# First layernorm statistics: the last batch pair moves from VectorE to ScalarE

A Trainium2 kernel in raw Bass, reviewed for correctness before it was run.

## The reference

~~~python
import numpy as np
import jax
import jax.numpy as jnp
def _softmax(x, axis=-1):
    return jax.nn.softmax(x, axis=axis)
def _gelu(x):
    return jax.nn.gelu(x, approximate=True)
def _silu(x):
    return jax.nn.silu(x)
def _sigmoid(x):
    return jax.nn.sigmoid(x)
def _layernorm(x, axis=-1, eps=1e-05):
    m = jnp.mean(x, axis=axis, keepdims=True)
    v = jnp.var(x, axis=axis, keepdims=True)
    return (x - m) / jnp.sqrt(v + eps)
def _scatter_add(tgt, idx, src, axis=0):
    return tgt.at[idx].add(src)
def _segment_sum(src, seg, n):
    return jax.ops.segment_sum(src, seg, n)
kernel_name = 'mk_recurrent_d1_jaxref_r8_d90832'
def setup_inputs(seed: int=0):
    np.random.seed(seed)
    _w = jnp.asarray
    def _L0_attn_setup():
        import jax, jax.numpy as jnp
        import numpy as np
        HID = 128
        RATIO = 4
        SELECT_K = 64
        WINDOW = 32
        N_HEADS = 16
        SCALE = 1.0 / np.sqrt(HID // N_HEADS)
        def _adjust(t, L):
            cur = t.shape[1]
            if cur < L:
                return jnp.pad(t, ((0, 0), (0, L - cur), (0, 0)))
            return t[:, :L]
        def _attend(x, Wq, bq, Wk, bk, Wv, bv):
            q = x @ Wq + bq
            k = x @ Wk + bk
            v = x @ Wv + bv
            s = jnp.einsum('...qd,...kd->...qk', q, k) * SCALE
            p = jax.nn.softmax(s, axis=-1)
            return jnp.einsum('...qk,...kd->...qd', p, v)
        key = jax.random.key(seed)
        ks = jax.random.split(key, 12)
        std = 0.02
        d = {'hidden_states': jax.random.normal(ks[0], (4, 512, HID), jnp.float32), 'Wq': jax.random.normal(ks[1], (HID, HID), jnp.float32) * std, 'bq': jnp.zeros((HID,), jnp.float32), 'Wk': jax.random.normal(ks[2], (HID, HID), jnp.float32) * std, 'bk': jnp.zeros((HID,), jnp.float32), 'Wv': jax.random.normal(ks[3], (HID, HID), jnp.float32) * std, 'bv': jnp.zeros((HID,), jnp.float32), 'Wo': jax.random.normal(ks[4], (3 * HID, HID), jnp.float32) * std, 'bo': jnp.zeros((HID,), jnp.float32), 'Wg': jax.random.normal(ks[5], (HID, 3), jnp.float32) * std, 'bg': jnp.zeros((3,), jnp.float32), 'Wc': jax.random.normal(ks[6], (RATIO * HID, HID), jnp.float32) * std, 'bc': jnp.zeros((HID,), jnp.float32), 'Ws': jax.random.normal(ks[7], (HID, 1), jnp.float32) * std, 'bs': jnp.zeros((1,), jnp.float32)}
        return d
    _L0_attn_in = _L0_attn_setup()
    def _L0_ffn_setup():
        import jax, jax.numpy as jnp
        import numpy as np
        HEADS = 8
        DIM = 128
        DIM_KEY = 64
        NUM_KEYS = 32
        TOPK = 16
        key = jax.random.key(seed)
        k1, k2, k3, k4, k5 = jax.random.split(key, 5)
        b, n = (4, 256)
        x = jax.random.normal(k1, (b, n, DIM), dtype=jnp.float32)
        Wq = jax.random.normal(k2, (2 * HEADS * DIM_KEY, DIM), dtype=jnp.float32) * 0.02
        keys = jax.random.normal(k3, (HEADS, NUM_KEYS, 2, DIM_KEY), dtype=jnp.float32)
        W_down = jax.random.normal(k4, (8192, DIM), dtype=jnp.float32)
        W_up = jax.random.normal(k5, (8192, DIM), dtype=jnp.float32)
        return {'x': x, 'Wq': Wq, 'keys': keys, 'W_down': W_down, 'W_up': W_up}
    _L0_ffn_in = _L0_ffn_setup()
    _d = {'L0_attn_hidden_states': _L0_attn_in['hidden_states'], 'L0_attn_Wq': _L0_attn_in['Wq'], 'L0_attn_bq': _L0_attn_in['bq'], 'L0_attn_Wk': _L0_attn_in['Wk'], 'L0_attn_bk': _L0_attn_in['bk'], 'L0_attn_Wv': _L0_attn_in['Wv'], 'L0_attn_bv': _L0_attn_in['bv'], 'L0_attn_Wo': _L0_attn_in['Wo'], 'L0_attn_bo': _L0_attn_in['bo'], 'L0_attn_Wg': _L0_attn_in['Wg'], 'L0_attn_bg': _L0_attn_in['bg'], 'L0_attn_Wc': _L0_attn_in['Wc'], 'L0_attn_bc': _L0_attn_in['bc'], 'L0_attn_Ws': _L0_attn_in['Ws'], 'L0_attn_bs': _L0_attn_in['bs'], 'L0_ffn_Wq': _L0_ffn_in['Wq'], 'L0_ffn_keys': _L0_ffn_in['keys'], 'L0_ffn_W_down': _L0_ffn_in['W_down'], 'L0_ffn_W_up': _L0_ffn_in['W_up']}
    _x0 = _d['L0_attn_hidden_states']
    _d['L0_attn_hidden_states'] = jax.random.normal(jax.random.fold_in(jax.random.key(seed), 1), (8, 512, 128), dtype=_x0.dtype)
    del _x0
    return _d
def reference(L0_attn_hidden_states, L0_attn_Wq, L0_attn_bq, L0_attn_Wk, L0_attn_bk, L0_attn_Wv, L0_attn_bv, L0_attn_Wo, L0_attn_bo, L0_attn_Wg, L0_attn_bg, L0_attn_Wc, L0_attn_bc, L0_attn_Ws, L0_attn_bs, L0_ffn_Wq, L0_ffn_keys, L0_ffn_W_down, L0_ffn_W_up):
    def _L0_attn_ref(hidden_states, Wq, bq, Wk, bk, Wv, bv, Wo, bo, Wg, bg, Wc, bc, Ws, bs):
        import jax, jax.numpy as jnp
        import numpy as np
        HID = 128
        RATIO = 4
        SELECT_K = 64
        WINDOW = 32
        N_HEADS = 16
        SCALE = 1.0 / np.sqrt(HID // N_HEADS)
        def _adjust(t, L):
            cur = t.shape[1]
            if cur < L:
                return jnp.pad(t, ((0, 0), (0, L - cur), (0, 0)))
            return t[:, :L]
        def _attend(x, Wq, bq, Wk, bk, Wv, bv):
            q = x @ Wq + bq
            k = x @ Wk + bk
            v = x @ Wv + bv
            s = jnp.einsum('...qd,...kd->...qk', q, k) * SCALE
            p = jax.nn.softmax(s, axis=-1)
            return jnp.einsum('...qk,...kd->...qd', p, v)
        B, L, H = hidden_states.shape
        gates = jax.nn.sigmoid(hidden_states @ Wg + bg)
        gates = gates / (gates.sum(-1, keepdims=True) + 1e-06)
        pad_c = -L % RATIO
        xc = jnp.pad(hidden_states, ((0, 0), (0, pad_c), (0, 0)))
        blocks = xc.reshape(B, -1, RATIO * H)
        compressed = blocks @ Wc + bc
        comp_out = _adjust(_attend(compressed, Wq, bq, Wk, bk, Wv, bv), L)
        k_eff = min(SELECT_K, L)
        scores = (hidden_states @ Ws + bs)[..., 0]
        _, idx = jax.lax.top_k(scores, k_eff)
        idx = jnp.sort(idx, axis=-1)
        selected = jnp.take_along_axis(hidden_states, idx[..., None], axis=1)
        sel_out = _adjust(_attend(selected, Wq, bq, Wk, bk, Wv, bv), L)
        W = min(WINDOW, L)
        pad_w = -L % W
        xw = jnp.pad(hidden_states, ((0, 0), (0, pad_w), (0, 0)))
        Lp = xw.shape[1]
        starts = np.arange(0, Lp - W + 1, W // 2)
        widx = starts[:, None] + np.arange(W)
        win = xw[:, widx]
        win_ctx = _attend(win, Wq, bq, Wk, bk, Wv, bv)
        win_out = _adjust(win_ctx.reshape(B, -1, H), L)
        combined = jnp.concatenate([comp_out * gates[..., 0:1], sel_out * gates[..., 1:2], win_out * gates[..., 2:3]], axis=-1)
        out = combined @ Wo + bo
        out = out * 0.5 + hidden_states * 0.5
        mu = out.mean(-1, keepdims=True)
        var = out.var(-1, keepdims=True)
        return (out - mu) * jax.lax.rsqrt(var + 1e-06)
    def _L0_ffn_ref(x, Wq, keys, W_down, W_up):
        import jax, jax.numpy as jnp
        import numpy as np
        HEADS = 8
        DIM = 128
        DIM_KEY = 64
        NUM_KEYS = 32
        TOPK = 16
        b, n, d = x.shape
        q = (x @ Wq.T).reshape(b, n, 2, HEADS, DIM_KEY).transpose(2, 0, 1, 3, 4)
        sim = jnp.einsum('pbnhd,hkpd->pbnhk', q, keys)
        sx, ix = jax.lax.top_k(sim[0], TOPK)
        sy, iy = jax.lax.top_k(sim[1], TOPK)
        all_scores = (sx[..., :, None] + sy[..., None, :]).reshape(b, n, HEADS, TOPK * TOPK)
        scores, pk_indices = jax.lax.top_k(all_scores, TOPK)
        wd = W_down[pk_indices]
        wu = W_up[pk_indices]
        h = jnp.einsum('bnd,bnhkd->bnhk', x, wd)
        h = jax.nn.gelu(h, approximate=False)
        h = h * jax.nn.softmax(scores, axis=-1)
        return jnp.einsum('bnhk,bnhkd->bnd', h, wu)
    x = L0_attn_hidden_states
    xn = _layernorm(x, axis=-1)
    s = _L0_attn_ref(xn, L0_attn_Wq, L0_attn_bq, L0_attn_Wk, L0_attn_bk, L0_attn_Wv, L0_attn_bv, L0_attn_Wo, L0_attn_bo, L0_attn_Wg, L0_attn_bg, L0_attn_Wc, L0_attn_bc, L0_attn_Ws, L0_attn_bs)
    g = _silu(_L0_ffn_ref(xn, L0_ffn_Wq, L0_ffn_keys, L0_ffn_W_down, L0_ffn_W_up))
    x = x + s * g
    return x
_drawn_inputs = setup_inputs
def setup_inputs(seed=0):
    import zlib
    import numpy as np
    out = dict(_drawn_inputs(seed))
    spreads = {'L0_attn_bq': (0.0, 0.8),
     'L0_attn_bk': (0.0, 0.8),
     'L0_attn_bv': (0.0, 0.8),
     'L0_attn_bo': (0.0, 0.1),
     'L0_attn_bg': (0.0, 0.8),
     'L0_attn_bc': (0.0, 0.8)}
    factors = {'L0_attn_Wq': 8.0,
     'L0_attn_Wk': 8.0,
     'L0_attn_Wv': 8.0,
     'L0_attn_Wo': 6.203,
     'L0_attn_Wg': 8.0,
     'L0_attn_Wc': 8.0,
     'L0_attn_Ws': 8.0}
    for name, (base, spread) in spreads.items():
        noise = np.random.default_rng([zlib.crc32(name.encode()), seed]).standard_normal(out[name].shape)
        drawn = base * np.exp(spread * noise) if base else spread * noise
        out[name] = jnp.asarray(drawn.astype(out[name].dtype))
    for name, factor in factors.items():
        out[name] = (out[name] * factor).astype(out[name].dtype)
    return out
~~~

## The kernel before

This version passed the check below.

Parts that the change does not touch are left out, as marked.

~~~python
from contextlib import ExitStack
import concourse.bass as bass
from concourse import mybir
from concourse.alu_op_type import AluOpType as ALU
F32 = mybir.dt.float32
ACT = mybir.ActivationFunctionType
AX_X = mybir.AxisListType.X
P = 128
RATIO = 4
SELECT_K = 64
WINDOW = 32
STEP_W = WINDOW // 2
N_HEADS = 16
COMP, SEL, WIN = range(3)
HEADS = 8
KEYS = 32
DKEY = 64
TOPK = 16
VECS = 2 * HEADS
ROW_LEN = [TOPK // (i + 1) for i in range(TOPK)]
CANDS = sum(ROW_LEN)
EARLY_LEN = [8 // (i + 1) for i in range(8)]
EARLY = sum(EARLY_LEN)
# ... lines 24 to 32 left out
RUNS = runs_of(ROW_LEN)
TAKEN = -1e30
NO_SCORE = -3.3e38
HALF_V = VECS // 2
HALF_H = HEADS // 2
def program(nc, x, wq, bq, wk, bk, wv, bv, wo, bo, wg, bg, wc, bc, ws, bs,
            ffn_wq, ffn_keys, ffn_down, ffn_up, out):
    B, L, D = x.shape
    assert D == P and L % P == 0 and B % 2 == 0
    TB = L // P
    TILES = B * TB
    BLOCKS = L // RATIO
    WPT = P // WINDOW
    WKEYS = STEP_W * (WPT - 1) + WINDOW
    WTOK = STEP_W * WPT * (TB - 1) + WKEYS
    CS = BLOCKS + SELECT_K
    LAST = 2
    SCALE = float((D // N_HEADS) ** -0.5)
    HK = HEADS * KEYS
    assert TB == 4 and BLOCKS == P and TB * WKEYS + CS <= 512 and 2 * HK <= 512
    ctx = ExitStack()
    with ctx:
        def sb(name, shape, dt=F32):
            return ctx.enter_context(nc.sbuf_tensor(name, shape, dt))
        def bank(name):
            return ctx.enter_context(nc.psum_tensor(name, [P, 512], F32))
        def sem(name):
            return ctx.enter_context(nc.semaphore(name))
# ... lines 61 to 124 left out
        pT_cs = sb("pT_cs", [P, 2, P])
        spare = sb("spare", [P, 2, TB, D])
        sum2, nmean2, sq2, var2, rstd2, nmr2 = (
            sb(n, [P, TB]) for n in ("sum2", "nmean2", "sq2", "var2", "rstd2", "nmr2"))
# ... lines 129 to 134 left out
        crest = sb("crest", [P, HEADS, CANDS])
        left = [sb(f"left{i}", [P, HEADS, CANDS]) for i in range(2)]
        best = [sb(f"best{i}", [P, HEADS, TOPK]) for i in range(2)]
        e_best = sb("e_best", [P, HEADS, TOPK])
        e_all = [sb(f"e_all{i}", [P, HEADS, CANDS]) for i in range(2)]
        e_left = [sb(f"e_left{i}", [P, HEADS, CANDS]) for i in range(2)]
        den = [sb(f"den{i}", [P, HEADS]) for i in range(2)]
        rden = [sb(f"rden{i}", [P, HEADS]) for i in range(2)]
        prob = sb("prob", [P, HEADS, CANDS])
        wgt = [sb(f"wgt{i}", [P, HEADS, CANDS]) for i in range(2)]
        wsum = sb("wsum", [P, LAST, CANDS])
        c_sb = sb("c_sb", [CANDS, L])
        actT = sb("actT", [CANDS, L])
        tanh_f = sb("tanh_f", [P, TB, D])
        tanh1_f = sb("tanh1_f", [P, TB, D])
        half_f = sb("half_f", [P, TB, D])
        y1 = sb("y1", [P, TB, D])
        y3 = sb("y3", [P, TB, D])
        y_sb = sb("y_sb", [P, TB, D])
        x_in = [sem(f"x_in{i}") for i in range(4)]
        keys_in, fwq_in, zw_in, down_in, w_late = (
            sem(n) for n in ("keys_in", "fwq_in", "zw_in", "down_in", "w_late"))
        FWQ_DMAS, ZW_DMAS, DOWN_DMAS, LATE_DMAS = 2, 2 + 4, len(RUNS), 9 + TB + 1 + len(RUNS)
        bqs_done = sem("bqs_done")
        consts = sem("consts")
        keysT_ready, keysT_out, fold_ready, sim_w_done, downT_ready, downT_out = (
            sem(n) for n in ("keysT_ready", "keysT_out", "fold_ready", "sim_w_done", "downT_ready", "downT_out"))
        stats1, mean1, norm1_ready, xn_done = (
            sem("stats1"), sem("mean1"), sem("norm1_ready"), [sem("xn_done_even"), sem("xn_done_odd")])
        pool_step = sem("pool_step")
        xt_full, xt_out, side_full, side_out = (sem(n) for n in ("xt_full", "xt_out", "side_full", "side_out"))
        zw_done, z_ready, z_done, gate_ready = (sem(n) for n in ("zw_done", "z_ready", "z_done", "gate_ready"))
        unit_full, unit_out = sem("unit_full"), sem("unit_out")
        sim_ready, sim_top8, sim_used, top_done = sem("sim_ready"), sem("sim_top8"), sem("sim_used"), sem("top_done")
        shift_done, early_ready, cand_ready = sem("shift_done"), sem("early_ready"), sem("cand_ready")
        best8, best8_out, best_done, left_done = sem("best8"), sem("best8_out"), sem("best_done"), sem("left_done")
        exp_done, den_done, rden_done = sem("exp_done"), sem("den_done"), sem("rden_done")
        exp_last, last_act, last_step, last_done = (sem(n) for n in ("exp_last", "last_act", "last_step", "last_done"))
        prob_done, wgt_done, head_sum, c_ready, c_out = (
            sem(n) for n in ("prob_done", "wgt_done", "head_sum", "c_ready", "c_out"))
        act_done, f_ready, tanh_done, f_out = sem("act_done"), sem("f_ready"), sem("tanh_done"), sem("f_out")
        sel_step, rank_out, rankT_ready, rankT_out, pick_done = (
            sem(n) for n in ("sel_step", "rank_out", "rankT_ready", "rankT_out", "pick_done"))
        gate_exp, gate_step, gate_sig, gate_inv = (sem(n) for n in ("gate_exp", "gate_step", "gate_sig", "gate_inv"))
        s_ready, max_done, p_exp, rinv_done, rgate_done, p_scaled = (
            sem(n) for n in ("s_ready", "max_done", "p_exp", "rinv_done", "rgate_done", "p_scaled"))
        out_ready, sums2, mean2, squares2, norm2_step, norm2_ready, s_done = (
            sem(n) for n in ("out_ready", "sums2", "mean2", "squares2", "norm2_step", "norm2_ready", "s_done"))
        y_step, y_free, y_done, y_stored = sem("y_step"), sem("y_free"), sem("y_done"), sem("y_stored")
        X_PARTS = [(0, 1), (1, 2), (2, 4), (4, B)]
        NORM_GROUPS = [(0, 1), (1, 2), (2, 4), (4, 6), (6, B)]
        POOL_NORMS = [1, 2, 4]
        ACT_NORMS = [3, 5, 6, 7]
        assert sorted([0] + POOL_NORMS + ACT_NORMS) == list(range(B))
        M_UNITS = 12
        (U_QW, U_KW, U_VW, U_COMP, U_SEL, U_SELT, U_QK, U_V,
         U_VWW, U_VWC, U_PTW, U_PTC) = range(M_UNITS)
        def m_unit(b, k):
            return M_UNITS * b + k
        x_v = x.rearrange("b (t p) d -> p (b t) d", p=P)
        out_v = out.rearrange("b (t p) d -> p (b t) d", p=P)
        CONSTS = 5 + WPT
        def wait_reg(eng, signal, value):
            eng.wait_ge(signal, value)
        def load_experts(eng, dst, src, signal):
            for i0, rows, length, at in RUNS:
                part = src[i0 * TOPK:(i0 + rows) * TOPK, :].rearrange("(i j) d -> i j d", j=TOPK)[:, 0:length, :]
                eng.dma_start(dst[at:at + rows * length, :], part).then_inc(signal, 16)
        block = ctx.enter_context(nc.Block())
        @block.sync
        def _(sp):
            for i, (b0, b1) in enumerate(X_PARTS):
                sp.dma_start(x_sb[:, TB * b0:TB * b1, :], x_v[:, TB * b0:TB * b1, :]).then_inc(x_in[i], 16)
            sp.dma_start(zw_sb[:, 0:1], ws[:, :]).then_inc(zw_in, 16)
            sp.dma_start(zw_sb[:, 1:4], wg[:, :]).then_inc(zw_in, 16)
            for k, src in enumerate([bs[0:1], bg[0:1], bg[1:2], bg[2:3]]):
                sp.dma_start(bz_sb[k * B:(k + 1) * B, :],
                             src.rearrange("(a n) -> a n", a=1).to_broadcast([B, 1])).then_inc(zw_in, 16)
            load_experts(sp, down_sb, ffn_down, down_in)
# ... lines 214 to 233 left out
            sp.wait_ge(y_done, B)
            sp.dma_start(out_v[:, TILES - TB:TILES - LAST, :], y_sb[:, 0:TB - LAST, :]).then_inc(y_stored, 16)
            sp.wait_ge(last_done, 1)
            sp.dma_start(out_v[:, TILES - LAST:TILES, :], y_sb[:, TB - LAST:TB, :]).then_inc(y_stored, 16)
            sp.wait_ge(y_stored, 16 * (B + 1))
        @block.gpsimd
        def _(pool):
            steps = [0]
            def step(ins):
                steps[0] += 1
                ins.then_inc(consts, 1)
                pool.wait_ge(consts, steps[0])
            nc.gpsimd.memset(zw_rows[:, :, :, :], 0.0)
            step(nc.gpsimd.memset(keysT[:, :, :, :], 0.0))
            step(nc.gpsimd.memset(ident[:, :], 0.0))
            step(nc.gpsimd.affine_select(out=ident[:, :], in_=ident[:, :], compare_op=ALU.not_equal, fill=1.0,
                                         base=0, pattern=[[-1, P]], channel_multiplier=1))
            nc.gpsimd.memset(neg_half[:, :], -0.5)
            nc.gpsimd.memset(ones_row[:, :], 1.0)
            nc.gpsimd.memset(zero_row[:, :], 0.0)
            nc.gpsimd.memset(rsum[:, :], 1.0)
            nc.gpsimd.memset(pT_cs[:, :, :], 0.0)
            step(nc.gpsimd.memset(win_mask[:, :, :], TAKEN))
            for w in range(WPT):
                step(nc.gpsimd.memset(win_mask[w * WINDOW:(w + 1) * WINDOW, :, w * STEP_W:w * STEP_W + WINDOW], 0.0))
            step(nc.gpsimd.iota(rank_row[:, :], pattern=[[1, SELECT_K]], base=1, channel_multiplier=0,
                                allow_small_or_imprecise_dtypes=True))
            for g, (b0, b1) in enumerate(NORM_GROUPS):
                pool.wait_ge(mean1, b1)
                t = slice(TB * b0, TB * b1)
                nc.gpsimd.tensor_scalar(var1[:, t], mv1[:, t, 1], 1e-5, None, ALU.add).then_inc(pool_step, 1)
                pool.wait_ge(pool_step, 3 * g + 1)
                nc.gpsimd.tensor_tensor(rstd1[:, t], var1[:, t], neg_half[:, t], ALU.pow).then_inc(pool_step, 1)
                pool.wait_ge(pool_step, 3 * g + 2)
                nc.gpsimd.tensor_tensor(prod1[:, t], mv1[:, t, 0], rstd1[:, t], ALU.mult).then_inc(pool_step, 1)
                pool.wait_ge(pool_step, 3 * g + 3)
                nc.gpsimd.tensor_scalar(nmr1[:, t], prod1[:, t], -1.0, None, ALU.mult).then_inc(norm1_ready, 1)
                pool.wait_ge(norm1_ready, g + 1)
                for b in range(b0, b1):
                    if b in POOL_NORMS:
                        for t in range(TB * b, TB * b + TB):
                            last = nc.gpsimd.tensor_scalar(xn_all[:, t, :], x_sb[:, t, :], rstd1[:, t:t + 1],
                                                           nmr1[:, t:t + 1], ALU.mult, ALU.add)
                        last.then_inc(xn_done[b % 2], 1)
            def build_cands(n, j, first):
                d = j % 2
                pool.wait_ge(top_done, 2 * n + 2)
                if not (first and n < 1):
                    pool.wait_ge(cand_ready, n)
                nc.gpsimd.tensor_tensor(shifted[:, :, :], top[d][:, :, :],
                                        top[d][:, :, 0:1].to_broadcast([P, VECS, TOPK]),
                                        ALU.subtract).then_inc(shift_done, 1)
                pool.wait_ge(shift_done, n + 1)
                if not (first and n < 2):
                    pool.wait_ge(left_done, 2 * n - 2)
                    pool.wait_ge(exp_done, n - 1)
                for dst, runs, done in ((early[d], runs_of(EARLY_LEN), early_ready), (cand[d], RUNS, cand_ready)):
                    for i0, rows, length, at in runs:
                        o = dst[:, :, at:at + rows * length].rearrange("p h (i j) -> p h i j", i=rows)
                        a = shifted[:, 0:HEADS, i0:i0 + rows].unsqueeze(3).to_broadcast([P, HEADS, rows, length])
                        c = shifted[:, HEADS:VECS, 0:length].unsqueeze(2).to_broadcast([P, HEADS, rows, length])
                        last = nc.gpsimd.tensor_tensor(o, a, c, ALU.add)
                    last.then_inc(done, 1)
            def weigh(n, j, first=False):
# ... lines 298 to 307 left out
                nc.gpsimd.tensor_tensor(wgt[d][:, :, :], prob[:, :, :],
                                        rden[d][:, :].unsqueeze(2).to_broadcast([P, HEADS, CANDS]),
                                        ALU.mult).then_inc(wgt_done, 1)
            def gelu_times_weights(b, t1=TB):
                pool.wait_ge(c_out, b + 1)
                nc.gpsimd.tensor_tensor(actT[:, 0:t1 * P], geluT[:, bass.ds(b * L, t1 * P)], c_sb[:, 0:t1 * P],
                                        ALU.mult).then_inc(act_done, 1)
            def sum_gates():
                pool.wait_ge(gate_exp, 1)
                nc.gpsimd.tensor_scalar(gexp1[:, :, :], gexp[:, :, :, :].rearrange("p g t b -> p g (t b)"), 1.0, None,
                                        ALU.add).then_inc(gate_step, 1)
                pool.wait_ge(gate_sig, 1)
                nc.gpsimd.tensor_tensor(gpair[:, :], gsig[:, 0, :], gsig[:, 1, :], ALU.add).then_inc(gate_step, 1)
                pool.wait_ge(gate_step, 2)
                nc.gpsimd.tensor_tensor(gall[:, :], gpair[:, :], gsig[:, 2, :], ALU.add).then_inc(gate_step, 1)
                pool.wait_ge(gate_step, 3)
                nc.gpsimd.tensor_scalar(gsum[:, :], gall[:, :], 1e-6, None, ALU.add).then_inc(gate_step, 1)
            def normalise_gates():
                pool.wait_ge(gate_inv, 1)
                nc.gpsimd.tensor_tensor(gates[:, :, :, :].rearrange("p g t b -> p g (t b)"), gsig[:, :, :],
                                        gnorm[:, :].unsqueeze(1).to_broadcast([P, 3, TILES]),
                                        ALU.mult).then_inc(gate_step, 1)
                pool.wait_ge(gate_step, 5)
            def scale_probs(b):
# ... lines 332 to 334 left out
                nc.gpsimd.tensor_tensor(rgate[:, TB:TB + 2], rinv[:, TB:TB + 2],
                                        gates[:, COMP:SEL + 1, 0, bass.ds(b, 1)].rearrange("p g a -> p (g a)"),
                                        ALU.mult).then_inc(rgate_done, 1)
                pool.wait_ge(rgate_done, b + 1)
                nc.gpsimd.tensor_tensor(p_win[:, :, :], p_win[:, :, :],
# ... lines 340 to 342 left out
                nc.gpsimd.tensor_tensor(p_cs[0:SELECT_K, BLOCKS:CS], p_cs[0:SELECT_K, BLOCKS:CS],
                                        rgate[0:SELECT_K, TB + 1:TB + 2].to_broadcast([SELECT_K, SELECT_K]),
                                        ALU.mult).then_inc(p_scaled, 1)
            def norm2(b):
                wait_reg(pool, squares2, b + 1)
                nc.gpsimd.tensor_scalar(var2[:, :], sq2[:, :], 1.0 / D, 4e-6, ALU.mult, ALU.add).then_inc(norm2_step, 1)
                pool.wait_ge(norm2_step, 2 * b + 1)
                nc.gpsimd.tensor_tensor(rstd2[:, :], var2[:, :], neg_half[:, 0:TB], ALU.pow).then_inc(norm2_step, 1)
                pool.wait_ge(norm2_step, 2 * b + 2)
                nc.gpsimd.tensor_tensor(nmr2[:, :], nmean2[:, :], rstd2[:, :], ALU.mult).then_inc(norm2_ready, 1)
            def finish_rows(b, t1=TB):
                t = slice(0, t1)
                pool.wait_ge(f_out, b + 1)
                nc.gpsimd.tensor_tensor(y1[:, t, :], tanh1_f[:, t, :], half_f[:, t, :], ALU.mult).then_inc(y_step, 1)
                pool.wait_ge(y_step, 2 * b + 1)
                pool.wait_ge(s_done, b + 1)
                nc.gpsimd.tensor_tensor(y3[:, t, :], y1[:, t, :], s_norm[:, t, :], ALU.mult).then_inc(y_step, 1)
                pool.wait_ge(y_step, 2 * b + 2)
                pool.wait_ge(y_free, b + 1)
                nc.gpsimd.tensor_tensor(y_sb[:, t, :], y3[:, t, :], x_sb[:, bass.ds(b * TB, t1), :],
                                        ALU.add).then_inc(y_done, 1)
            def body(b, first=False):
                for j in range(TB):
# ... lines 366 to 375 left out
                    if j == TB - 1 and not first:
                        finish_rows(b - 1)
                    if j == 2 and first:
                        sum_gates()
                    if j == TB - 1 and first:
                        normalise_gates()
                        scale_probs(b)
            body(0, first=True)
            for b in range(1, B):
                body(b)
            weigh(TILES - 2, 0)
            norm2(B - 1)
            gelu_times_weights(B - 1, TB - LAST)
            finish_rows(B - 1, TB - LAST)
        @block.scalar
        def _(act):
            act.dma_start(keys_sb[:, :, :], ffn_keys.rearrange("(t h) k s c -> (h k) t (s c)", t=2)).then_inc(keys_in, 16)
            for half in range(2):
                act.dma_start(fwq_sb[half * DKEY:(half + 1) * DKEY, :, :],
                              ffn_wq[bass.ts(half, HEADS * DKEY), :].rearrange("(h c) d -> c h d", h=HEADS)
                              ).then_inc(fwq_in, 16)
            def norm_rows(b):
                act.wait_ge(norm1_ready, 1 + [b0 <= b < b1 for b0, b1 in NORM_GROUPS].index(True))
                for t in range(TB * b, TB * b + TB):
                    last = nc.scalar.activation(xn_all[:, t, :], x_sb[:, t, :], ACT.Identity,
                                                bias=nmr1[:, t:t + 1], scale=rstd1[:, t:t + 1])
                last.then_inc(xn_done[b % 2], 1)
            for b in range(B):
                act.wait_ge(xt_full, b + 1)
                nc.scalar.activation(xT_all[:, bass.ts(b, L)], scratch[b % 2][:, :], ACT.Copy).then_inc(xt_out, 1)
                if b == 0:
                    act.wait_ge(consts, 1)
                    act.wait_ge(zw_in, 16 * ZW_DMAS)
                    for r in range(B):
                        last = nc.scalar.activation(zw_rows[:, r, :, r], zw_sb[:, :], ACT.Copy)
                    last.then_inc(zw_done, 1)
                if b + 2 in ACT_NORMS:
                    norm_rows(b + 2)
            act.wait_ge(z_ready, 1)
            nc.scalar.activation(z_sb[:, :], z_bank[0:4 * B, :], ACT.Identity, bias=bz_sb[:, 0:1]).then_inc(z_done, 1)
            act.wait_ge(downT_ready, 1)
            nc.scalar.activation(downT[:, :], c_bank[:, 0:CANDS], ACT.Copy).then_inc(downT_out, 1)
            for b in range(B):
                act.wait_ge(side_full, b + 1)
                nc.scalar.activation(geluT[:, bass.ts(b, L)], side_bank[b % 2][0:CANDS, :],
                                     ACT.Gelu).then_inc(side_out, 1)
            act.wait_ge(w_late, 16 * LATE_DMAS)
            nc.scalar.activation(bqs_sb[:, :], bq_sb[:, :], ACT.Copy, scale=SCALE).then_inc(bqs_done, 1)
            act.wait_ge(bqs_done, 1)
            act.wait_ge(gate_ready, 1)
            nc.scalar.activation(gexp[:, :, :, :],
                                 z_bank[:, 0:4 * TILES].rearrange("p (t g b) -> p g t b", g=4, b=B)[:, 1:4, :, :],
                                 ACT.Exp, scale=-1.0).then_inc(gate_exp, 1)
            def exps(n, j, first=False, last_tile=False):
                d = j % 2
                act.wait_ge(cand_ready, n + 1)
                if not (first and n < 2):
                    act.wait_ge(wgt_done, n - 1)
                nc.scalar.activation(e_all[d][:, :, :], cand[d][:, :, :], ACT.Exp)
                act.wait_ge(left_done, 2 * n + 2)
                nc.scalar.activation(e_left[d][:, :, :], left[d][:, :, :], ACT.Exp).then_inc(exp_done, 1)
                if not (first and n < 1):
                    act.wait_ge(den_done, n)
                if not (first and n < 2):
                    act.wait_ge(rden_done, n - 1)
                if last_tile:
                    nc.scalar.activation(e_best[:, :, :], best[d][:, :, :], ACT.Exp).then_inc(exp_last, 1)
                    return
                for h in range(HEADS):
                    last = nc.scalar.activation(e_best[:, h, :], best[d][:, h, :], ACT.Exp,
                                                accum_out=den[d][:, h:h + 1])
                last.then_inc(den_done, 1)
            def unit(b, k, outs):
                act.wait_ge(unit_full, m_unit(b, k) + 1)
                for dst, cols, bias, scale in outs:
                    src = scratch[k % 2][0:dst.shape[0], cols:cols + dst.shape[1]]
                    if bias is None:
                        last = nc.scalar.activation(dst, src, ACT.Copy)
                    else:
                        last = nc.scalar.activation(dst, src, ACT.Identity, bias=bias[:, 0:1], scale=scale)
                last.then_inc(unit_out, 1)
            def moments(b):
                act.wait_ge(out_ready, b + 1)
                for j in range(TB):
                    last = nc.scalar.activation(spare[:, 0, j, :], out_bank[:, bass.ts(j, D)], ACT.Identity,
                                                accum_out=sum2[:, j:j + 1])
                last.then_inc(sums2, 1)
                act.wait_ge(sums2, b + 1)
                nc.scalar.activation(nmean2[:, :], sum2[:, :], ACT.Copy, scale=-1.0 / D).then_inc(mean2, 1)
                act.wait_ge(mean2, b + 1)
                for j in range(TB):
                    last = nc.scalar.activation(spare[:, 1, j, :], out_bank[:, bass.ts(j, D)], ACT.Square,
                                                bias=nmean2[:, j:j + 1], accum_out=sq2[:, j:j + 1])
                last.then_inc(squares2, 1)
            def norm_attention(b):
                act.wait_ge(norm2_ready, b + 1)
                for j in range(TB):
                    last = nc.scalar.activation(s_norm[:, j, :], out_bank[:, bass.ts(j, D)], ACT.Identity,
                                                bias=nmr2[:, j:j + 1], scale=rstd2[:, j:j + 1])
                last.then_inc(s_done, 1)
            def weights_out(b, t1=TB):
                act.wait_ge(c_ready, TB * b + t1)
                nc.scalar.activation(c_sb[:, 0:t1 * P], c_bank[0:CANDS, 0:t1 * P], ACT.Copy).then_inc(c_out, 1)
            def silu_parts(b, t0=0, t1=TB):
                act.wait_ge(f_ready, b + (1 if t0 == 0 else 2))
                f_v = (f_bank if t0 == 0 else last_f)[:, :].rearrange("p (t d) -> p t d", t=TB)[:, t0:t1, :]
                nc.scalar.activation(tanh_f[:, t0:t1, :], f_v, ACT.Tanh, scale=0.5).then_inc(tanh_done, 1)
                half = nc.scalar.activation(half_f[:, t0:t1, :], f_v, ACT.Copy, scale=0.5)
                if t0 > 0:
                    half.then_inc(f_out, 1)
                    return
                act.wait_ge(tanh_done, b + 1)
                nc.scalar.activation(tanh1_f[:, t0:t1, :], tanh_f[:, t0:t1, :], ACT.Identity,
                                     bias=1.0).then_inc(f_out, 1)
            def body(b, first=False):
                for j in range(TB):
# ... lines 492 to 498 left out
                    if j == 0:
                        act.wait_ge(unit_full, m_unit(b, U_QW) + 1)
                        overlap = bass.AP(scratch[U_QW % 2], 0, [[512, P], [STEP_W, L // WINDOW], [1, WINDOW]])
                        nc.scalar.activation(qw[:, :].rearrange("p (w t) -> p w t", t=WINDOW), overlap, ACT.Identity,
                                             bias=bqs_sb[:, 0:1], scale=SCALE).then_inc(unit_out, 1)
                        unit(b, U_KW, [(kw[:, :], 0, bk_sb, 1.0)])
                        unit(b, U_VW, [(vw[:, :], 0, bv_sb, 1.0)])
                        unit(b, U_COMP, [(csT[:, 0:BLOCKS], 0, bc_sb, 1.0)])
                    if j == 1:
                        if first:
                            act.wait_ge(rankT_ready, 1)
                            nc.scalar.activation(rankT[:, :, :], f_bank[:, 0:TILES].rearrange("p (t b) -> p t b", b=B),
                                                 ACT.Copy).then_inc(rankT_out, 1)
# ... lines 512 to 524 left out
                    if j == (3 if first else 2):
                        act.wait_ge(max_done, b + 1)
                        for g in range(TB):
                            nc.scalar.activation(p_win[:, g, :], s_bank[:, bass.ts(g, WKEYS)], ACT.Exp,
                                                 bias=nmax[:, g:g + 1], accum_out=rsum[:, g:g + 1])
                        nc.scalar.activation(p_cs[:, 0:BLOCKS], s_bank[:, TB * WKEYS:TB * WKEYS + BLOCKS], ACT.Exp,
                                             bias=nmax[:, TB:TB + 1], accum_out=rsum[:, TB:TB + 1])
                        nc.scalar.activation(p_cs[0:SELECT_K, BLOCKS:CS],
                                             s_bank[0:SELECT_K, TB * WKEYS + BLOCKS:TB * WKEYS + CS], ACT.Exp,
                                             bias=nmax[0:SELECT_K, TB + 1:TB + 2],
                                             accum_out=rsum[0:SELECT_K, TB + 1:TB + 2]).then_inc(p_exp, 1)
                    if j == 3:
                        if not first:
                            silu_parts(b - 1)
                        unit(b, U_PTW, [(pT_win[0:WKEYS, :, :].rearrange("p t q -> p (t q)"), 0, None, 1.0)])
                        unit(b, U_PTC, [(pT_cs[:, 0, :], 0, None, 1.0),
                                        (pT_cs[0:SELECT_K, 1, 0:SELECT_K], P, None, 1.0)])
            body(0, first=True)
            for b in range(1, B):
                body(b)
            exps(TILES - 2, 0)
            moments(B - 1)
            exps(TILES - 1, 1, last_tile=True)
            weights_out(B - 1, TB - LAST)
            norm_attention(B - 1)
# ... lines 550 to 552 left out
        def _(dve):
            def stats_of(src, st, mv, counter, before, done):
                for j in range(TB):
                    last = nc.vector.bn_stats(st[:, j, :], src(j))
                last.then_inc(counter, 1)
                wait_reg(dve, counter, before + 1)
                for j in range(TB):
                    last = nc.vector.bn_aggr(mv[:, j, :], st[:, j, :])
                last.then_inc(done, 1)
            def row_stats(b):
                t = TB * b
                stats_of(lambda j: x_sb[:, t + j, :], st1[:, t:t + TB, :], mv1[:, t:t + TB, :], stats1, b, mean1)
            dve.wait_ge(x_in[0], 16)
            row_stats(0)
            dve.wait_ge(x_in[1], 16)
            row_stats(1)
            dve.wait_ge(consts, 1)
            dve.wait_ge(keysT_ready, 1)
            for half in range(2):
                c = slice(half * DKEY, (half + 1) * DKEY)
                last = nc.vector.tensor_copy(keysT[c, :, half, :], f_bank[c, 0:HK].rearrange("p (h k) -> p h k", k=KEYS))
            last.then_inc(keysT_out, 1)
            dve.wait_ge(norm1_ready, 1)
            for t in range(TB):
                last = nc.vector.tensor_scalar(xn_all[:, t, :], x_sb[:, t, :], rstd1[:, t:t + 1],
                                               nmr1[:, t:t + 1], ALU.mult, ALU.add)
            last.then_inc(xn_done[0], 1)
            for b in range(2, B):
                if b == 4:
                    dve.wait_ge(fold_ready, 1)
                    nc.vector.tensor_copy(sim_w[:, :].rearrange("p (s h k) -> p h s k", s=2, h=HEADS),
                                          sim_bank[1][:, :].rearrange("p (h s k) -> p h s k", s=2, h=HEADS)
                                          ).then_inc(sim_w_done, 1)
                for i, (b0, b1) in enumerate(X_PARTS):
                    if b == b0:
                        dve.wait_ge(x_in[i], 16)
                row_stats(b)
            def invert_sums(n, j, first):
                d = j % 2
                wait_reg(dve, den_done, n + 1)
                if not (first and n < 2):
                    dve.wait_ge(wgt_done, n - 1)
                nc.vector.reciprocal(rden[d][:, :], den[d][:, :]).then_inc(rden_done, 1)
            def sort_scores(n, j, first=False, dens=True, midway=None):
                d = j % 2
                if not (first and n == 2):
                    if not (first and n < 2):
                        dve.wait_ge(shift_done, n - 1)
                    wait_reg(dve, sim_ready, n + 1)
                    for h in range(2):
                        for v in range(h * HALF_V, (h + 1) * HALF_V):
                            last = nc.vector.max(top[d][:, v, 0:8], sim_bank[d][:, bass.ts(v, KEYS)])
                        last.then_inc(sim_top8, 1)
                for h in range(2):
                    if not (first and n < 1):
# ... lines 608 to 613 left out
                    last.then_inc(sim_used, 1)
                if midway is not None:
                    midway()
                for h in range(2):
# ... lines 618 to 621 left out
                    if dens and h == 0:
                        invert_sums(n - 2, j, first)
            def take_best(n, j, first=False, midway=None):
                d = j % 2
                halves = [range(h * HALF_H, (h + 1) * HALF_H) for h in range(2)]
# ... lines 627 to 660 left out
            def select_tokens(n):
# ... lines 662 to 683 left out
                chain(k, nc.vector.tensor_tensor_scan(sel_cnt[:, :], sel_mask[:, :], zero_row[0:B, :], 0.0,
                                                      ALU.add, ALU.add))
                nc.vector.tensor_tensor(sel_rank[:, :], sel_cnt[:, :], sel_mask[:, :], ALU.mult).then_inc(rank_out, 1)
            def invert_gates():
                dve.wait_ge(gate_step, 1)
# ... lines 689 to 736 left out
            nc.vector.tensor_reduce(wsum[:, 0, :], wgt[1 - d][:, :, :].rearrange("p h c -> p c h"), AX_X,
                                    ALU.add).then_inc(head_sum, 1)
            dve.wait_ge(exp_last, 1)
            nc.vector.tensor_reduce(den[d][:, :], e_best[:, :, :], AX_X, ALU.add).then_inc(den_done, 1)
            invert_sums(n, 1, False)
            dve.wait_ge(exp_done, n + 1)
# ... lines 743 to 747 left out
            nc.vector.tensor_tensor(wgt[d][:, :, :], prob[:, :, :],
                                    rden[d][:, :].unsqueeze(2).to_broadcast([P, HEADS, CANDS]),
                                    ALU.mult).then_inc(wgt_done, 1)
            dve.wait_ge(wgt_done, n + 1)
            nc.vector.tensor_reduce(wsum[:, 1, :], wgt[d][:, :, :].rearrange("p h c -> p c h"), AX_X,
                                    ALU.add).then_inc(head_sum, 1)
            dve.wait_ge(c_ready, n + 1)
            nc.vector.tensor_tensor(actT[:, (TB - LAST) * P:L], geluT[:, (TILES - LAST) * P:TILES * P],
                                    last_c[0:CANDS, cols], ALU.mult).then_inc(last_act, 1)
            dve.wait_ge(f_out, B + 1)
            nc.vector.scalar_tensor_tensor(y1[:, t, :], tanh_f[:, t, :], 1.0, half_f[:, t, :],
                                           ALU.add, ALU.mult).then_inc(last_step, 1)
            dve.wait_ge(last_step, 1)
            dve.wait_ge(s_done, b + 1)
            nc.vector.tensor_tensor(y3[:, t, :], y1[:, t, :], s_norm[:, t, :], ALU.mult).then_inc(last_step, 1)
            dve.wait_ge(last_step, 2)
            dve.wait_ge(y_free, B)
            nc.vector.tensor_tensor(y_sb[:, t, :], y3[:, t, :], x_sb[:, TILES - LAST:TILES, :],
                                    ALU.add).then_inc(last_done, 1)
        @block.tensor
        def _(pe):
            mm = nc.tensor.matmul
            def fold_weights():
# ... lines 771 to 779 left out
                last.then_inc(fold_ready, 1)
            def fill(u, parity, after=None):
                if not (isinstance(u, int) and u < 2):
                    wait_reg(pe, unit_out, u - 1)
# ... lines 784 to 809 left out
            def expert_weights(n, j, first=False):
# ... lines 811 to 815 left out
                last.then_inc(c_ready, 1)
            def experts_out(b, tiles=range(TB), done=None, dst=f_bank):
                if done is not None:
                    pe.wait_ge(done, 1)
# ... lines 820 to 963 left out
_INS = ["L0_attn_hidden_states", "L0_attn_Wq", "L0_attn_bq", "L0_attn_Wk", "L0_attn_bk", "L0_attn_Wv",
        "L0_attn_bv", "L0_attn_Wo", "L0_attn_bo", "L0_attn_Wg", "L0_attn_bg", "L0_attn_Wc", "L0_attn_bc",
        "L0_attn_Ws", "L0_attn_bs", "L0_ffn_Wq", "L0_ffn_keys", "L0_ffn_W_down", "L0_ffn_W_up"]
def kernel(**inputs):
# ... lines 968 to 972 left out
    for name in _INS:
        a = np.ascontiguousarray(inputs[name])
        arrays[f"in_{name}"] = a
        args.append(nc.dram_tensor(f"in_{name}", a.shape, mybir.dt.from_np(a.dtype), kind="ExternalInput").ap())
    shape = inputs["L0_attn_hidden_states"].shape
    args.append(nc.dram_tensor("out_0", shape, F32, kind="ExternalOutput").ap())
# ... lines 979 to 982 left out
~~~

## The change

VectorE computes the mean and variance of every batch before the first layernorm, and that work sits at the head of the kernel. The change hands the last norm group, batches 6 and 7, to ScalarE. ScalarE waits for the last input part and sums `x / D` through `accum_out` into the mean column of `mv1`. It then sums `(mean - x)^2` into the variance column, and GpSimd divides that by `D` as it adds the epsilon. VectorE stops after batch 5, and two new semaphores carry the handover.

~~~diff
--- before.py
+++ after.py
@@ -158,8 +158,9 @@
         bqs_done = sem("bqs_done")
         consts = sem("consts")
         keysT_ready, keysT_out, fold_ready, sim_w_done, downT_ready, downT_out = (
             sem(n) for n in ("keysT_ready", "keysT_out", "fold_ready", "sim_w_done", "downT_ready", "downT_out"))
+        act_means, act_squares = sem("act_means"), sem("act_squares")
         stats1, mean1, norm1_ready, xn_done = (
             sem("stats1"), sem("mean1"), sem("norm1_ready"), [sem("xn_done_even"), sem("xn_done_odd")])
         pool_step = sem("pool_step")
         xt_full, xt_out, side_full, side_out = (sem(n) for n in ("xt_full", "xt_out", "side_full", "side_out"))
@@ -182,8 +183,9 @@
             sem(n) for n in ("out_ready", "sums2", "mean2", "squares2", "norm2_step", "norm2_ready", "s_done"))
         y_step, y_free, y_done, y_stored = sem("y_step"), sem("y_free"), sem("y_done"), sem("y_stored")
         X_PARTS = [(0, 1), (1, 2), (2, 4), (4, B)]
         NORM_GROUPS = [(0, 1), (1, 2), (2, 4), (4, 6), (6, B)]
+        ACT_STATS = 6
         POOL_NORMS = [1, 2, 4]
         ACT_NORMS = [3, 5, 6, 7]
         assert sorted([0] + POOL_NORMS + ACT_NORMS) == list(range(B))
         M_UNITS = 12
@@ -258,11 +260,15 @@
                 step(nc.gpsimd.memset(win_mask[w * WINDOW:(w + 1) * WINDOW, :, w * STEP_W:w * STEP_W + WINDOW], 0.0))
             step(nc.gpsimd.iota(rank_row[:, :], pattern=[[1, SELECT_K]], base=1, channel_multiplier=0,
                                 allow_small_or_imprecise_dtypes=True))
             for g, (b0, b1) in enumerate(NORM_GROUPS):
-                pool.wait_ge(mean1, b1)
                 t = slice(TB * b0, TB * b1)
-                nc.gpsimd.tensor_scalar(var1[:, t], mv1[:, t, 1], 1e-5, None, ALU.add).then_inc(pool_step, 1)
+                if b0 == ACT_STATS:
+                    pool.wait_ge(act_squares, 1)
+                    nc.gpsimd.tensor_scalar(var1[:, t], mv1[:, t, 1], 1.0 / D, 1e-5, ALU.mult, ALU.add).then_inc(pool_step, 1)
+                else:
+                    pool.wait_ge(mean1, b1)
+                    nc.gpsimd.tensor_scalar(var1[:, t], mv1[:, t, 1], 1e-5, None, ALU.add).then_inc(pool_step, 1)
                 pool.wait_ge(pool_step, 3 * g + 1)
                 nc.gpsimd.tensor_tensor(rstd1[:, t], var1[:, t], neg_half[:, t], ALU.pow).then_inc(pool_step, 1)
                 pool.wait_ge(pool_step, 3 * g + 2)
                 nc.gpsimd.tensor_tensor(prod1[:, t], mv1[:, t, 0], rstd1[:, t], ALU.mult).then_inc(pool_step, 1)
@@ -399,8 +405,18 @@
                 for t in range(TB * b, TB * b + TB):
                     last = nc.scalar.activation(xn_all[:, t, :], x_sb[:, t, :], ACT.Identity,
                                                 bias=nmr1[:, t:t + 1], scale=rstd1[:, t:t + 1])
                 last.then_inc(xn_done[b % 2], 1)
+            act.wait_ge(x_in[3], 16)
+            for t in range(TB * ACT_STATS, TILES):
+                last = nc.scalar.activation(spare[:, 0, t % TB, :], x_sb[:, t, :], ACT.Identity, scale=1.0 / D,
+                                            accum_out=mv1[:, t, 0:1])
+            last.then_inc(act_means, 1)
+            act.wait_ge(act_means, 1)
+            for t in range(TB * ACT_STATS, TILES):
+                last = nc.scalar.activation(spare[:, 1, t % TB, :], x_sb[:, t, :], ACT.Square, scale=-1.0,
+                                            bias=mv1[:, t, 0:1], accum_out=mv1[:, t, 1:2])
+            last.then_inc(act_squares, 1)
             for b in range(B):
                 act.wait_ge(xt_full, b + 1)
                 nc.scalar.activation(xT_all[:, bass.ts(b, L)], scratch[b % 2][:, :], ACT.Copy).then_inc(xt_out, 1)
                 if b == 0:
@@ -576,9 +592,9 @@
             for t in range(TB):
                 last = nc.vector.tensor_scalar(xn_all[:, t, :], x_sb[:, t, :], rstd1[:, t:t + 1],
                                                nmr1[:, t:t + 1], ALU.mult, ALU.add)
             last.then_inc(xn_done[0], 1)
-            for b in range(2, B):
+            for b in range(2, ACT_STATS):
                 if b == 4:
                     dve.wait_ge(fold_ready, 1)
                     nc.vector.tensor_copy(sim_w[:, :].rearrange("p (s h k) -> p h s k", s=2, h=HEADS),
                                           sim_bank[1][:, :].rearrange("p (h s k) -> p h s k", s=2, h=HEADS)
~~~

## The check

The check is the build for the chip, then a run in the instruction-level simulator with its race detector on. The run must end, and the outputs must be finite and agree with the reference within bounds. The ways it can end:

A. it passes
B. a data race: two accesses to the same memory (SBUF, PSUM or DRAM) that nothing orders, a PSUM bank conflict among them
C. a semaphore race: a wait that different increments can meet, or an increment or clear that is not ordered with a wait and can change what the wait sees
D. deadlock or hang: instructions wait on each other for ever, whether the build finds the cycle, the simulator stops, or the run times out
E. NaN or inf turns up in an output or on the way
F. wrong values: finite, but they differ from the reference by more than the check allows
G. a read of memory that was never written or still holds another tile's data, or an access out of bounds
H. the build refuses the kernel: no space, an operand or instruction that the hardware rules do not allow, or a check of the builder such as low-precision accumulation
I. the chip stops the program with an error

## The review, before the run

**Input.** ScalarE reads `x_sb` tiles 24 to 31. They arrive with `X_PARTS[3] = (4, B)`, and `act.wait_ge(x_in[3], 16)` covers that single DMA. SP issues the four input DMAs without waiting, so this wait cannot block.

**`mv1`.** VectorE now writes tiles 0 to 23 and ScalarE writes 24 to 31, so their writes are disjoint. The second pass reads `mv1[:, t, 0:1]` as bias after `act.wait_ge(act_means, 1)`. GpSimd reads both columns after `act_squares`, whose instruction follows both passes. `accum_out` needs no initial value, because `moments` uses it the same way on `sum2`.

**Counts.** `mean1` now reaches 6, and the visible waits ask for 1, 2, 4 and 6. Group 4 (`b0 == 6`) takes the new branch. `stats1` reaches 6 and is waited on up to 6. `pool_step` still gets three increments per group, so `3 * g + k` holds. `norm1_ready` still reaches 5. `act_means` and `act_squares` each get one increment against a wait of 1. No visible line needs `mean1` at 8; a wait in the omitted SP or PE lines is possible but unlikely.

**Deadlock.** The new ScalarE block depends only on the input DMA. VectorE still waits for `fold_ready` at `b == 4`, which is inside `range(2, ACT_STATS)`, so the `sim_w` copy survives. `norm_rows(6)` needs `norm1_ready` at 5, which needs `act_squares`, issued earlier on ScalarE. There is no cycle.

**Numerics.** `scale=1.0 / D` makes the accumulator the mean. `Square` with `scale=-1.0` and bias equal to the mean gives squared deviations. GpSimd then applies `1.0 / D, 1e-5, ALU.mult, ALU.add`. This is the biased variance of the reference.

**Operands.** `Identity` and `Square` with `accum_out`, and the two-op GpSimd `tensor_scalar`, already occur in `moments` and `norm2`. Two more semaphores stay below the 256 on the core, of which some are reserved.

**`spare`, the least trusted place.** It is `[P, 2, TB, D]` with `TB = 4`. Each pass runs eight tiles, and the output is `spare[:, 0, t % TB, :]`. Tiles 24, 25, 26 and 27 write slots 0 to 3; tiles 28, 29, 30 and 31 write the same four slots again. No wait stands between the write at `t = 24` and the one at `t = 28`. The only increment of the pass is on the last instruction, and `act.wait_ge(act_means, 1)` comes after the loop. The second pass repeats this on `spare[:, 1, ...]`.

Nobody reads these bytes, so values would not suffer. A race detector judges accesses, though, and program order on one engine may not count as ordering.

The older code suggests it does not count. `exps` waits on ScalarE's own `den_done` at `n` before rewriting the single `e_best`. Outside the last tile, nothing visible reads `e_best`, and `den` is already guarded by `rden_done`. GpSimd waits on its own `cand_ready` before rewriting `shifted`. `moments` gives each `j` its own slot in `spare`, and between batches it passes waits on its own `sums2` and `mean2`. Every visible reuse on one engine has a self-wait between; these two loops have none.

Later use of `spare` in `moments(0)` is safe: `norm_rows(6)` waits on `norm1_ready`, which follows `act_squares`.

The suspicion would close only if the detector accepts in-order writes of one engine to the same bytes, and no line shown establishes that.

Chances: A 27%, B 64%, C 2%, D 2%, E 1%, F 2%, G 1%, H 1%, I 0%.

Forecast: B.

## The result

The version failed with a data race.

~~~text
RaceCondition: Single-core race (core 0)
WRITE(spare) without proper synchronization with prior op WRITE(spare) which is Activation instruction #4, but this WRITE is only synchronized with Activation instructions through #0.
Prior Instruction I-1164 : ACT Activation wait:S[x_in3]>=16 out=[dt.float32@spare_set:[[1024, 128], [1, 128]], dt.float32@mv1_set+48:[[64, 128], [1, 1]]] in=[dt.float32@x_sb_set+3072:[[4096, 128], [1, 128]], 0, 0.0078125, 0] func=ActivationFunctionType.Identity 
Current Instruction I-1168 : ACT Activation out=[dt.float32@spare_set:[[1024, 128], [1, 128]], dt.float32@mv1_set+56:[[64, 128], [1, 1]]] in=[dt.float32@x_sb_set+3584:[[4096, 128], [1, 128]], 0, 0.0078125, 0] func=ActivationFunctionType.Identity 
~~~

## The repair

A later version passed the same check. Against the failing version:

~~~diff
--- before.py
+++ after.py
@@ -402,24 +402,24 @@
                               ).then_inc(fwq_in, 16)
             def norm_rows(b):
                 act.wait_ge(norm1_ready, 1 + [b0 <= b < b1 for b0, b1 in NORM_GROUPS].index(True))
                 for t in range(TB * b, TB * b + TB):
                     last = nc.scalar.activation(xn_all[:, t, :], x_sb[:, t, :], ACT.Identity,
                                                 bias=nmr1[:, t:t + 1], scale=rstd1[:, t:t + 1])
                 last.then_inc(xn_done[b % 2], 1)
             act.wait_ge(x_in[3], 16)
             for t in range(TB * ACT_STATS, TILES):
-                last = nc.scalar.activation(spare[:, 0, t % TB, :], x_sb[:, t, :], ACT.Identity, scale=1.0 / D,
+                last = nc.scalar.activation(spare[:, t // TB - ACT_STATS, t % TB, :], x_sb[:, t, :], ACT.Identity, scale=1.0 / D,
                                             accum_out=mv1[:, t, 0:1])
             last.then_inc(act_means, 1)
             act.wait_ge(act_means, 1)
             for t in range(TB * ACT_STATS, TILES):
-                last = nc.scalar.activation(spare[:, 1, t % TB, :], x_sb[:, t, :], ACT.Square, scale=-1.0,
+                last = nc.scalar.activation(spare[:, t // TB - ACT_STATS, t % TB, :], x_sb[:, t, :], ACT.Square, scale=-1.0,
                                             bias=mv1[:, t, 0:1], accum_out=mv1[:, t, 1:2])
             last.then_inc(act_squares, 1)
             for b in range(B):
                 act.wait_ge(xt_full, b + 1)
                 nc.scalar.activation(xT_all[:, bass.ts(b, L)], scratch[b % 2][:, :], ACT.Copy).then_inc(xt_out, 1)
                 if b == 0:
                     act.wait_ge(consts, 1)
                     act.wait_ge(zw_in, 16 * ZW_DMAS)
                     for r in range(B):
~~~

## Which parts matter

Each of these was run through the same check:

- only the part of the repair at lines 411 to 411 (from `last = nc.scalar.activation(spare[:, 0, t % TB, :], x_sb[:, t, :], ACT`) of the failing version: failed with a data race, as before
- only the part of the repair at lines 416 to 416 (from `last = nc.scalar.activation(spare[:, 1, t % TB, :], x_sb[:, t, :], ACT`) of the failing version: failed with a data race, as before

## Why

The fault is in the two new loops on ScalarE, in where they put the elementwise output that nobody wants. `spare` is `sb("spare", [P, 2, TB, D])` with `TB = 4`, so each of its two halves holds four slots of 128 columns. Each loop runs `for t in range(TB * ACT_STATS, TILES)`, which is tiles 24 to 31, eight trips.

The first loop writes `spare[:, 0, t % TB, :]`. Tiles 24, 25, 26 and 27 give slots 0, 1, 2 and 3. Tiles 28, 29, 30 and 31 give slots 0, 1, 2 and 3 again.

The only increment of that loop is `last.then_inc(act_means, 1)`, on its last instruction. The only wait for it, `act.wait_ge(act_means, 1)`, stands after the loop. Nothing separates the write of tile 24 from that of tile 28.

The message names exactly this pair. The prior instruction reads `x_sb_set+3072`, and 3072 / 128 = 24. The current one reads `x_sb_set+3584`, and 3584 / 128 = 28. Their accumulators, `mv1_set+48` and `mv1_set+56`, are column 0 of tiles 24 and 28 at two columns per tile. Both put their main output at the start of `spare_set`.

The detector says that the later write is "only synchronized with Activation instructions through #0". Up to there ScalarE has issued its DMAs and waited on `x_in[3]`, which is an SP DMA. It has waited on no completion of its own, and the detector does not take ScalarE's program order in its place.

The repair indexes with `spare[:, t // TB - ACT_STATS, t % TB, :]`. For tiles 24 to 27, `t // TB - ACT_STATS` is 6 - 6 = 0, and for tiles 28 to 31 it is 7 - 6 = 1. The eight trips of one loop then write eight different slots, and no two of them overlap.

The second loop now covers the same eight slots as the first. Those rewrites are ordered by `act.wait_ge(act_means, 1)`, which was there already, and the repaired version passed.

Both changed lines are needed. With only line 411 changed, the second loop still writes `spare[:, 1, t % TB, :]` for tiles 24 and 28 with no wait between. With only line 416 changed, the first loop still collides as in the message. Both partial versions failed with a data race; their own messages are not shown.

The repair removes the overlap within each loop and does not just quieten the check. It changes none of the values that go on: the results leave through `accum_out` into `mv1`, at a different column for each tile, and no visible line reads `spare`.

The rest of the change went unaltered into the version that passed. That covers the narrowed VectorE loop, the GpSimd branch on `ACT_STATS`, the two semaphores and the `Square` arithmetic, so none of it is the fault.

The evidence does not settle whether a self-wait between tiles 27 and 28 would also have passed; that is not run. Nor does it show how the failing version's output compares with the reference, since the race ended its run.

## On a chip

In the code shown only the checker objects: both writes go to `spare`, which no visible line reads, so the order in which they land cannot change an output. The Trainium skill's "VectorE: DVE Perf Modes" measures stale same-engine read-after-write without a semaphore, but nothing shown measures two overlapping writes from ScalarE.

## The review in hindsight

The review was right about the letter and the place. The deciding step was counting `t % TB` against the trip count: "Tiles 24, 25, 26 and 27 write slots 0 to 3; tiles 28, 29, 30 and 31 write the same four slots again." It then looked for a wait between tiles 24 and 28 and found the only one after the loop. The tool's message names that very pair.

The second good step was not to dismiss the overlap because "Nobody reads these bytes". The review asked instead whether program order on one engine counts as ordering. It drew the answer from passing code, where `exps` waits on its own `den_done` and `moments` gives each `j` its own slot. It kept 27% on a pass because no line states the detector's rule, which was fair.

It also said that the second pass repeats the collision on `spare[:, 1, ...]`. The partial runs bear this out, since repairing one loop alone still failed. The parts it called safe all went unchanged into the version that passed. There is no real flaw to name.

## What to carry to other kernels

When a loop writes a throwaway output beside `accum_out`, count the distinct slots its index yields against its trips. Under this check a second such write to the same bytes needs a wait for the first one's completion, or an explicit drain, between the two, even on one engine and even if nobody reads them. When work moves to a borrowed scratch buffer, check that the buffer and the index into it give enough slots for the new trip count: as first indexed, `spare` gave four slots per pass and the new loops ran eight trips each. Fix every loop that shares the pattern, since repairing only one of the two here still failed.
